# A change to a kernel

A Trainium2 kernel in raw Bass. Each change is traced through the code before it is run; then its result is given, and at the end why.

## The inputs

The reference program's inputs, by name, type and shape:

~~~text
x: float32 [8, 100, 128]
ctx_1024: float32 [8, 1444, 128]
ctxb_2048x8: float32 [8, 1444, 8]
mask_1x1xSxS2_bk0: bool [1, 1, 100, 1444]
g_xattn: float32 [2]
g_ffn: float32 [2]
L0_xattn_Wq: float32 [128, 128]
L0_xattn_bq: float32 [128]
L0_xattn_Wk: float32 [128, 128]
L0_xattn_bk: float32 [128]
L0_xattn_Wv: float32 [128, 128]
L0_xattn_bv: float32 [128]
L0_xattn_Wo: float32 [128, 128]
L0_xattn_bo: float32 [128]
L0_ffn_gate_weight: float32 [64, 128]
L0_ffn_e_bias: float32 [64]
L0_ffn_w1: float32 [64, 64, 128]
L0_ffn_w2: float32 [64, 128, 64]
L0_ffn_w3: float32 [64, 64, 128]
L0_ffn_shared_gate: float32 [128, 128]
L0_ffn_shared_up: float32 [128, 128]
L0_ffn_shared_down: float32 [128, 128]
L1_xattn_Wq: float32 [128, 128]
L1_xattn_bq: float32 [128]
L1_xattn_Wk: float32 [128, 128]
L1_xattn_bk: float32 [128]
L1_xattn_Wv: float32 [128, 128]
L1_xattn_bv: float32 [128]
L1_xattn_Wo: float32 [128, 128]
L1_xattn_bo: float32 [128]
L1_ffn_router_w: float32 [8, 128]
L1_ffn_gate_w: float32 [8, 352, 128]
L1_ffn_up_w: float32 [8, 352, 128]
L1_ffn_down_w: float32 [8, 128, 352]
~~~

## The kernel

This version passes the check below. Parts that the changes do not touch are left out, as marked.

~~~python
from contextlib import ExitStack
import concourse.bass as bass
from concourse import mybir
F32 = mybir.dt.float32
F32R = mybir.dt.float32r
BF16 = mybir.dt.bfloat16
U8 = mybir.dt.uint8
ALU = mybir.AluOpType
ACT = mybir.ActivationFunctionType
AX = mybir.AxisListType.X
B, S, D = 8, 100, 128
NK = 1444
KEY_TILE = 121
KEY_TILES = -(-NK // KEY_TILE)
LAST_ROWS = NK - (KEY_TILES - 1) * KEY_TILE
NKP = KEY_TILES * KEY_TILE
H, DH, G, J = 16, 8, 4, 4
HQ = H * S
GQ = J * S
# ... lines 20 to 22 left out
SCALE = float(DH) ** -0.5
# ... lines 24 to 26 left out
HALF = TOK // 2
HB = B // 2
# ... lines 29 to 32 left out
UNITS0 = E0 // 2 + 1
E1, I1 = 8, 352
UNITS1 = E1 * I1 // 128
# ... lines 36 to 58 stand in the diff
def rows_of(t):
# ... lines 60 to 67 stand in the diff
            "xnT3a_0", "xnT3a_1", "logits1a", "xnT3b", "logits1b", "wT1", "moe_sum1", "y1_0", "y1_1"]
ACT_STEPS = ["root0", "xnT0_0", "xnT0_1", "tanh", "energy_exp",
             "root1a", "xnT1a_0", "xnT1a_1", "router0a", "root1b", "xnT1b", "router0b", "wT0", "yT0",
             "root2", "xnT2_0", "xnT2_1",
             "root3a", "xnT3a_0", "xnT3a_1", "root3b", "xnT3b", "router1", "wT1", "yT1"]
PE_MARK = {name: i + 1 for i, name in enumerate(PE_STEPS)}
ACT_MARK = {name: i + 1 for i, name in enumerate(ACT_STEPS)}
def flamingo(nc, a, out, scratch):
    with ExitStack() as ctx:
        def sb(name, shape, dt=F32):
            return ctx.enter_context(nc.sbuf_tensor(name, shape, dt))
        def sem(name):
            return ctx.enter_context(nc.semaphore(name))
# ... lines 81 to 88 stand in the diff
        ones_f = sb("ones_f", [128, 128])
        zero_b = sb("zero_b", [128, 512], BF16)
        tie_mask = sb("tie_mask", [100, 8, 8])
        gates = sb("gates", [128, 4])
# ... lines 93 to 101 left out
        wr0 = sb("wr0", [128, E0])
        wr1 = sb("wr1", [128, E1])
        ebias = sb("ebias", [100, E0])
# ... lines 105 to 114 left out
        negq = sb("negq", [100, NK], BF16)
# ... lines 116 to 120 left out
        egate = sb("egate", [KEY_TILE, B * KEY_TILES])
        ctxT = [sb(f"ctxT{i}", [128, NKP]) for i in range(2)]
        khi = [sb(f"khi{i}", [128, NK], F32R) for i in range(2)]
        klo = [sb(f"klo{i}", [128, NK], F32R) for i in range(2)]
        kst = [sb(f"kst{i}", [128, G, NK], F32R) for i in range(2)]
        vraw = [sb(f"vraw{i}", [KEY_TILE, V_PER, 128]) for i in range(2)]
        vaug = [sb(f"vaug{i}", [128, KEY_TILES, H * 9 + 24]) for i in range(2)]
        qsel = sb("qsel", [128, G, TOK], F32R)
# ... lines 129 to 137 stand in the diff
        rden = sb("rden", [100, H])
        onorm = sb("onorm", [100, D])
        onormT = sb("onormT", [128, S])
# ... lines 141 to 143 left out
        def over(host, off, shape, dt=F32):
# ... lines 145 to 177 left out
        ps = ctx.enter_context(nc.psum_tensor("ps", [128, 2, 512], F32))
        pm = ctx.enter_context(nc.psum_tensor("pm", [128, 4, 512], F32))
        po = ctx.enter_context(nc.psum_tensor("po", [128, 512], F32))
        pc = ctx.enter_context(nc.psum_tensor("pc", [128, 512], F32))
# ... lines 182 to 190 left out
        dve_done = sem("dve_done")
        act_done = sem("act_done")
        pe_done = sem("pe_done")
# ... lines 194 to 203 stand in the diff
            "gate_ready", "up_ready", "silu_done", "prod_done", "weighted", "h_high", "h_low", "w_high", "w_low",
            "down_done", "w_out")) for l in range(2)]
        for l in range(2):
# ... lines 207 to 212 left out
        def _(dve):
            n = [0]
            def step(ins, name=None):
                n[0] += 1
                ins.then_inc(dve_done, 1)
# ... lines 218 to 220 left out
            def several(instructions, name=None):
                for ins in instructions:
                    n[0] += 1
                    ins.then_inc(dve_done, 1)
# ... lines 225 to 243 left out
            def first_k_low(l):
                for c, (lo, w) in enumerate(CHUNKS):
                    dve.wait_ge(A[l]["khi_ready"], c + 1)
                    nc.vector.scalar_tensor_tensor(klo[0][:, lo:lo + w], first_k_bank[c][:, 0:w], bk[l][:, 0:1],
                                                   khi[0][:, lo:lo + w], ALU.add, ALU.subtract)\
                        .then_inc(A[l]["klo_ready"], 1)
# ... lines 250 to 271 left out
            def energy_gates():
                dve.wait_ge(energy_in, 32 * B)
                en = tmpf[0:KEY_TILE, 0:B * KEY_TILES * 8].rearrange("p (t e) -> p t e", e=8)
                step(nc.vector.scalar_tensor_tensor(en, en, -1.0, en, ALU.mult, ALU.max))
                step(nc.vector.tensor_reduce(egate[:], en, AX, ALU.add))
                step(nc.vector.tensor_scalar(egate[:], egate[:], 10.0 / 8.0, -1.0, ALU.mult, ALU.add), "energy")
                dve.wait_ge(act_done, ACT_MARK["energy_exp"])
# ... lines 279 to 328 stand in the diff
                    nc.vector.reciprocal(rden[:].unsqueeze(2), turned[:, :, DH:DH + 1]).then_inc(s["tail_step"], 1)
                    dve.wait_ge(s["tail_step"], b * TAIL + 1)
                    nc.vector.tensor_tensor(onorm[:].rearrange("q (h d) -> q h d", d=DH), turned[:, :, 0:DH],
                                            rden[:].unsqueeze(2).broadcast_to([S, H, DH]), ALU.mult)\
                        .then_inc(s["onorm_ready"], 1)
                def take_back(b):
                    dve.wait_ge(s["tail_ready"], 3 * b + 2)
                    nc.vector.tensor_copy(onormT[:], pc[:, 0:S]).then_inc(s["onormT_ready"], 1)
# ... lines 337 to 340 left out
                def slots(b):
                    for t in range(KEY_TILES):
                        if b >= 1 and t == TURN_OUT_SLOT + 1:
                            normalise(b - 1)
                        if b >= 1 and t == TURN_BACK_SLOT + 1:
                            take_back(b - 1)
                        if b >= 1 and t == OUT_SLOT + 1:
# ... lines 348 to 363 stand in the diff
                for b in range(1, B - 1):
                    slots(b)
                layer_norm(2 * l + 1, "a")
# ... lines 367 to 369 left out
                dve.wait_ge(s["qstack_ready"], G * B)
                dve.wait_ge(s["pv_done"], KEY_TILES * (B - 1))
# ... lines 372 to 382 left out
            def experts(l):
# ... lines 384 to 394 left out
                units = (UNITS0, UNITS1)[l]
# ... lines 396 to 485 left out
            dve.wait_ge(consts_late, len(CONSTS_LATE) * 16)
# ... lines 487 to 506 left out
        def _(pool):
            nc.gpsimd.memset(maskT_u[:, KEY_TILES - 1, :], 0).then_inc(pool_init, 1)
            nc.gpsimd.memset(tmpf[:], 1.0).then_inc(pool_init, 1)
            for i in range(2):
                nc.gpsimd.memset(ctxT[i][:, NK:NKP], 0.0).then_inc(pool_init, 1)
                nc.gpsimd.memset(vaug[i][:], 1.0).then_inc(pool_init, 1)
                pool.wait_ge(pool_init, 3 * i + 4)
                nc.gpsimd.memset(kst[i][96:128, :, :].bitcast(F32), 1.0).then_inc(pool_init, 1)
                pool.wait_ge(pool_init, 3 * i + 5)
            def attention(l):
                s = A[l]
# ... lines 518 to 527 stand in the diff
                        pool.wait_ge(s["pv_done"], b * KEY_TILES - KEY_TILES)
                    for g in range(G):
                        nc.gpsimd.tensor_tensor(
                            qst[par][0:96, g * GQ:(g + 1) * GQ].rearrange("p (j q) -> p j q", q=S),
                            qsel[0:96, g, bass.ds(b * S, S)].unsqueeze(1).broadcast_to([96, J, S]),
                            head_mask[0:96, :].unsqueeze(2).broadcast_to([96, J, S]),
                            ALU.mult).then_inc(s["qstack_ready"], 1)
                def values(b, c, par):
                    pool.wait_ge(s["vraw_ready"], b * 3 + (c + 1))
                    if c == 0 and not (isinstance(b, int) and b < 2):
                        pool.wait_ge(s["pv_done"], b * KEY_TILES - KEY_TILES)
                    raw = vraw[(c + par) % 2]
                    raw4 = raw[:].rearrange("p t (h e) -> p t h e", e=DH)
                    dst = vaug[par][0:KEY_TILE, c * V_PER:(c + 1) * V_PER, 0:H * 9].rearrange("p t (h e) -> p t h e", e=9)[:, :, :, 0:DH]
                    bias = bv[l][0:KEY_TILE, :].rearrange("p (h e) -> p h e", e=DH).unsqueeze(1)\
                        .broadcast_to([KEY_TILE, V_PER, H, DH])
                    nc.gpsimd.tensor_tensor(raw4 if l else dst, raw4, bias, ALU.add).then_inc(s["v_written"], 1)
                    if l == 1:
                        pool.wait_ge(s["v_written"], b * (3 * ops) + (c * ops + 1))
                        gate = egate[:, bass.ds(b * KEY_TILES + c * V_PER, V_PER)]
                        nc.gpsimd.tensor_tensor(dst, raw4, gate.unsqueeze(2).unsqueeze(3)
# ... lines 549 to 556 stand in the diff
                    pool.wait_ge(pe_done, PE_MARK["y0_1"])
                    for i in range(2):
                        nc.gpsimd.memset(vaug[i][:], 1.0).then_inc(pool_init, 1)
                    pool.wait_ge(pool_init, 12)
# ... lines 561 to 566 stand in the diff
                    pool.wait_ge(dve_done, marks["gate_ready"])
                for c in range(V_CHUNKS):
                    values(0, c, 0)
                pool.wait_ge(s["qsel_in"], 3 * G * 16)
                score_queries(0, 0)
                if l == 0:
                    pool.wait_ge(mask_in, 48)
                    pool.wait_ge(dve_done, marks["any_b"])
                    nc.gpsimd.tensor_scalar(negT[:], maskT_u[:], 1.0, BIG, ALU.subtract, ALU.mult).then_inc(pool_init, 1)
                    pool.wait_ge(pool_init, 9)
                    nc.gpsimd.tensor_tensor(negT[:], negT[:], any_b[0:KEY_TILE, :].unsqueeze(1)
                                            .broadcast_to([KEY_TILE, KEY_TILES, S]), ALU.mult).then_inc(pool_init, 1)
# ... lines 579 to 582 left out
            def experts(l):
                m = M[l]
                def weigh(u, slot):
                    pool.wait_ge(m["wb_in"][slot], landed(u, slot, RING, 16 * SPREADS[l]))
                    for v in range(2):
# ... lines 588 to 590 left out
                        nc.gpsimd.tensor_tensor(hw[v], tu[v], wb[slot][:, v * HALF:(v + 1) * HALF],
                                                ALU.mult).then_inc(m["weighted"], 1)
                units = (UNITS0, UNITS1)[l]
# ... lines 594 to 604 left out
        def _(act):
# ... lines 606 to 637 left out
            def router0(part):
                b0, b1 = PARTS[part]
                act.wait_ge(pe_done, PE_MARK[f"logits0{part}"])
                step(nc.scalar.activation(rsc[:, b0 * E0:b1 * E0], logits_of[part][0:S, 0:(b1 - b0) * E0], ACT.Exp,
                                          scale=-1.0), f"router0{part}")
            def attention(l):
                s = A[l]
                def exp_group(b, t, g):
                    r, n = rows_of(t), (b * KEY_TILES + t) * G + g
                    act.wait_ge(s["scores_ready"], n + 1)
                    if b * KEY_TILES + t >= 2:
                        act.wait_ge(s["pv_done"], b * KEY_TILES + (t - 1))
                    nc.scalar.activation(probs[t % 2][0:r, g * GQ:(g + 1) * GQ], ps[0:r, n % 2, 0:GQ], ACT.Exp,
                                         scale=SCALE).then_inc(s["probs_ready"], 1)
                def k_high(b, c):
# ... lines 653 to 662 stand in the diff
                    nc.scalar.copy(vraw[(c + b) % 2][:].rearrange("p t n -> p (t n)"), pc[0:KEY_TILE, :])\
                        .then_inc(s["vraw_ready"], 1)
                def outputs(b):
                    act.wait_ge(s["pv_done"], b * KEY_TILES + KEY_TILES)
                    if b >= 1:
                        act.wait_ge(s["onorm_ready"], b)
                    nc.scalar.copy(oraw[:], po[:, 0:GQ]).then_inc(s["oraw_ready"], 1)
                def slots(b):
                    for t in range(KEY_TILES):
                        exp_group(b, t, 0)
                        exp_group(b, t, 1)
# ... lines 674 to 679 stand in the diff
                        if b < B - 1 and 0 <= t - V_SLOT < V_CHUNKS:
                            v_raw(b + 1, t - V_SLOT)
                        if b == B - 1:
                            if t == 0:
                                root(2 * l + 1, "a")
                            if t == TURN_SLOT:
                                part_turned(2 * l + 1, 0)
                                part_turned(2 * l + 1, 1)
                            if t == LOGITS_SLOT and l == 0:
# ... lines 689 to 694 stand in the diff
                    step(nc.scalar.activation(egate[:], egate[:], ACT.Exp, scale=-1.0), "energy_exp")
                for b in range(1, B):
                    slots(b)
                outputs(B - 1)
            def weights_high(l, u, slot):
                m = M[l]
                act.wait_ge(m["w_in"][slot], landed(u, slot, RING, 16))
# ... lines 702 to 704 left out
            def silu(l, u, v):
# ... lines 706 to 709 left out
                nc.scalar.activation(sg[v], ps[:, v, 0:HALF], ACT.Silu).then_inc(m["silu_done"], 1)
            def experts(l):
# ... lines 712 to 717 left out
                units = (UNITS0, UNITS1)[l]
# ... lines 719 to 781 left out
        def _(pe):
# ... lines 783 to 787 left out
            def transpose_tokens(p):
                for v in range(2):
                    pe.wait_ge(dve_done, marks[f"xn{p}_{v}"])
                    for b in range(HB):
                        mm = nc.tensor.transpose(ps[:, v, b * 128:b * 128 + S], xn[:, v * HB + b, :], ident[0:S, 0:S])
# ... lines 793 to 798 left out
            def first_k(l):
                s = A[l]
                pe.wait_ge(s["ctx_in"][0], 16)
# ... lines 802 to 804 left out
            def first_v(l):
                s = A[l]
                for c in range(V_CHUNKS):
                    for i in range(V_PER):
                        t = c * V_PER + i
                        mm = nc.tensor.matmul(first_v_bank[c][0:KEY_TILE, i * 128:(i + 1) * 128],
                                              ctxT[0][:, t * KEY_TILE:(t + 1) * KEY_TILE], wv[l][:],
                                              start=True, stop=True)
                    mm.then_inc(s["vproj_done"], 1)
            def turn(p, part):
                b0, b1 = PARTS[part]
                for lo in range(b0, b1, HB):
                    v = (lo - b0) // HB
                    pe.wait_ge(dve_done, marks[f"xn{p}{part}_{v}"])
                    for b in range(lo, min(lo + HB, b1)):
                        dst = pm[:, v, :] if part == "a" else ps[:, 0, :]
                        mm = nc.tensor.transpose(dst[:, (b - lo) * 128:(b - lo) * 128 + S], xn[:, b, :], ident[0:S, 0:S])
                    step(mm, f"xnT{p}{part}" + (f"_{v}" if part == "a" else ""))
            def logits(l, part):
                w, e = ((wr0, E0), (wr1, E1))[l]
                b0, b1 = PARTS[part]
                pe.wait_ge(act_done, ACT_MARK[f"xnT{2 * l + 1}{part}" + ("_1" if part == "a" else "")])
                for b in range(b0, b1):
                    dst, i = (logits_of[part], b - b0) if l == 0 else (logits_at, b)
                    mm = nc.tensor.matmul(dst[0:S, i * e:(i + 1) * e], xnT[:, b * S:(b + 1) * S], w[:],
# ... lines 830 to 836 stand in the diff
                        pe.wait_ge(s["ctx_in"][b % 2], landed(b, b % 2, 2, 16))
# ... lines 838 to 844 stand in the diff
                                     stop=True).then_inc(s["kproj_done"], 1)
                def v_chunk(b, c):
                    if c > 0:
                        pe.wait_ge(s["vraw_ready"], b * 3 + c)
                    elif b < B - 1:
                        pe.wait_ge(s["klo_ready"], b * 3 + 6)
                    else:
                        pe.wait_ge(s["tail_step"], (b - 2) * TAIL + OUT_TAKEN)
                    for i in range(V_PER):
                        t = c * V_PER + i
                        mm = nc.tensor.matmul(pc[0:KEY_TILE, i * 128:(i + 1) * 128],
# ... lines 856 to 884 stand in the diff
                        if l == 0 and b == 0:
# ... lines 886 to 898 stand in the diff
                                              negT[0:r, t, :].unsqueeze(1).broadcast_to([r, J, S]),
                                              start=False, stop=True)
                    mm.then_inc(s["scores_ready"], 1)
                def weigh(b, t):
                    r = rows_of(t)
                    pe.wait_ge(s["probs_ready"], (b * KEY_TILES + t) * G + G)
                    if t == 0:
                        pe.wait_ge(s["v_written"], (b * 3 + 3) * (1, 2)[l])
                        if b >= 1:
                            pe.wait_ge(s["oraw_ready"], b)
                    for g in range(G):
                        for j in range(J):
                            h = J * g + j
                            mm = nc.tensor.matmul(po[32 * j:32 * j + 32, g * S:(g + 1) * S],
                                                  vaug[b % 2][0:r, t, 9 * h:9 * h + 32],
                                                  probs[t % 2][0:r, h * S:(h + 1) * S],
                                                  start=(t == 0 and g == 0), stop=(t == KEY_TILES - 1),
                                                  tile_position=(0, 32 * j), skip_group_check=True)
# ... lines 917 to 923 stand in the diff
                    for g in range(G):
                        mm = nc.tensor.transpose(pc[0:S, g * 128:(g + 1) * 128], oraw[:, g * S:(g + 1) * S], ident[:])
                    mm.then_inc(s["tail_ready"], 1)
                def turn_back(b):
                    pe.wait_ge(s["onorm_ready"], b + 1)
                    nc.tensor.transpose(pc[:, 0:S], onorm[:], ident[0:S, 0:S]).then_inc(s["tail_ready"], 1)
# ... lines 930 to 933 left out
                def beside(b, t):
# ... lines 935 to 940 left out
                    if b < B - 2 and 0 <= t - K_SLOT < 3:
                        k_chunk(b + 2, t - K_SLOT)
                    if b < B - 1 and 0 <= t - V_SLOT < V_CHUNKS:
                        v_chunk(b + 1, t - V_SLOT)
                    if b == B - 1 and t == TURN_SLOT:
                        turn(2 * l + 1, "a")
                    if b == B - 1 and t == LOGITS_SLOT:
# ... lines 948 to 976 stand in the diff
                turn_out(B - 1)
                turn_back(B - 1)
                project(B - 1)
            def experts(l, opening=False):
                m = M[l]
                units = (UNITS0, UNITS1)[l]
                def product(dst, hi, lo, x_high, x_low, alone):
                    for k, (w, x) in enumerate(((hi, x_high), (lo, x_high), (hi, x_low))):
                        mm = nc.tensor.matmul(dst, w, x, start=(alone and k == 0), stop=(alone and k == 2),
# ... lines 986 to 1018 left out
                for v in range(2):
                    mm = nc.tensor.matmul(pm[:, v, 0:HALF], zero_b[:, 0:128], zero_b[:, 0:HALF], start=False, stop=True,
# ... lines 1021 to 1023 left out
                for v in range(2):
                    for b in range(HB):
                        mm = nc.tensor.transpose(ps[0:S, v, b * D:(b + 1) * D], yT[:, (v * HB + b) * S:(v * HB + b + 1) * S],
                                                 ident[:])
                    step(mm, f"y{l}_{v}")
            def weights_across(l, e):
                pe.wait_ge(dve_done, marks[f"weights{l}"])
                w3 = rw[:, 0:B * e].rearrange("p (b e) -> p b e", e=e)
                for b in range(B):
                    mm = nc.tensor.transpose(pm[0:e, b // HB, (b % HB) * 128:(b % HB) * 128 + S], w3[:, b, :],
# ... lines 1034 to 1052 left out
            for b in range(B):
                for c in range(b + 1):
                    mm = nc.tensor.matmul(pc[0:S, b * E0:(b + 1) * E0], (before_b[:] if c == b else ones_b[0:S, 0:S]),
# ... lines 1056 to 1070 left out
        def _(sp):
            sp.dma_start(xres[:], a["x"].rearrange("b q d -> q b d")).then_inc(x_in, 16)
            def context(l, b, par):
                s = A[l]
                if not (isinstance(b, int) and b < 2):
                    sp.wait_ge(s["vproj_done"], b * 3 - 3)
                sp.dma_start(ctxT[par][:, 0:NK], a["ctxT"][bass.ds(b, 1)].rearrange("a p n -> p (a n)"))\
                    .then_inc(s["ctx_in"][par], 16)
            def stack(l, b, par):
                s = A[l]
                sp.wait_ge(s["klo_ready"], b * 3 + 3)
                if not (isinstance(b, int) and b < 2):
                    sp.wait_ge(s["pv_done"], b * KEY_TILES - KEY_TILES)
                for g in range(G):
# ... lines 1085 to 1091 stand in the diff
                                    ("bo", bo)):
                    tile_of[f"{name}{l}"] = tiles[l]
            context(0, 0, 0)
            for name in CONSTS_EARLY:
                sp.dma_start(tile_of[name][:], a[name]).then_inc(consts_early, 16)
            sp.dma_start(mask_u[:], a["mask"]).then_inc(mask_in, 16)
            sp.wait_ge(pool_init, 1)
# ... lines 1099 to 1101 left out
            sp.dma_start(maskT_u[0:LAST_ROWS, KEY_TILES - 1, :], a["maskT"][full:NK]).then_inc(mask_in, 16)
            for name in CONSTS_LATE:
                sp.dma_start(tile_of[name][:], a[name]).then_inc(consts_late, 16)
            sp.wait_ge(pool_init, 2)
            context(0, 1, 1)
            def energies():
                en = tmpf[0:KEY_TILE, 0:B * KEY_TILES * 8].rearrange("p (b t e) -> p b t e", b=B, e=8)
                for b in range(B):
                    sp.dma_start(en[:, b, 0:KEY_TILES - 1, :],
                                 a["ctxb"][b, 0:full].rearrange("(t p) e -> p t e", p=KEY_TILE)).then_inc(energy_in, 16)
                    sp.dma_start(en[0:LAST_ROWS, b, KEY_TILES - 1, :], a["ctxb"][b, full:NK]).then_inc(energy_in, 16)
            def attention(l):
                stack(l, 0, 0)
                for part, tile, mark in ((0, qhi, "qhi"), (1, qhi, "qhi"), (2, qlo, "q_ready")):
                    sp.wait_ge(dve_done, marks[f"{mark}{l}"])
                    for g in range(G):
                        sp.dma_start(qsel[32 * part:32 * part + 32, g, :].bitcast(F32),
                                     tile[32 * g:32 * g + 32, :].bitcast(F32)).then_inc(A[l]["qsel_in"], 16)
                if l == 0:
# ... lines 1121 to 1133 stand in the diff
                def weights(u, slot):
                    if not (isinstance(u, int) and u < RING):
                        sp.wait_ge(m["w_low"], u - (RING - 1))
                    sp.dma_start(wts[slot][:], a[f"experts{l}"][bass.ds(u, 1)].rearrange("a p c n -> p (a c) n"))\
                        .then_inc(m["w_in"][slot], 16)
                def spread(u, slot):
                    if not (isinstance(u, int) and u < RING):
                        sp.wait_ge(m["weighted"], u * 2 - (2 * RING - 2))
# ... lines 1142 to 1146 left out
                    else:
                        sp.dma_start(wb[slot][:], scratch[1][bass.ds(u * 16, 16), :].unsqueeze(1)
                                     .broadcast_to([16, 8, TOK])).then_inc(m["wb_in"][slot], 16)
                for u in range(RING):
                    weights(u, u)
                sp.wait_ge(act_done, ACT_MARK[f"wT{l}"])
                if l == 0:
                    sp.dma_start(scratch[0][0:E0, :], wT).then_inc(m["w_out"], 16)
                    sp.dma_start(scratch[0][E0:E0 + 2, :].rearrange("a (b n) -> a b n", n=100),
                                 ones_f[0:2, 0:100].unsqueeze(1).broadcast_to([2, 8, 100])).then_inc(m["w_out"], 16)
                    sp.wait_ge(m["w_out"], 32)
                else:
                    per = UNITS1 * STRETCHES[1] // E1
                    sp.dma_start(scratch[1].rearrange("(e s) t -> e s t", s=per),
                                 wT[0:E1, :].unsqueeze(1).broadcast_to([E1, per, TOK])).then_inc(m["w_out"], 16)
                    sp.wait_ge(m["w_out"], 16)
# ... lines 1163 to 1178 left out
            sp.wait_ge(dve_done, marks["moe_out1_1"])
            sp.dma_start(out.rearrange("b q d -> q b d"), xres[:]).then_inc(out_done, 16)
            sp.wait_ge(out_done, 16)
_IN = ["x", "ctxT", "ctxb", "mask", "maskT", "experts0", "experts1"] + CONSTS_EARLY + CONSTS_LATE
def kernel(**inputs):
# ... lines 1184 to 1186 left out
    i = {k: np.asarray(v) for k, v in inputs.items()}
    a = {"x": i["x"], "ctxT": i["ctx_1024"].transpose(0, 2, 1), "ctxb": i["ctxb_2048x8"]}
    mask = i["mask_1x1xSxS2_bk0"][0, 0]
    a["mask"], a["maskT"] = mask, mask.T
    f = np.float32
# ... lines 1192 to 1199 stand in the diff
    for l in range(2):
        w = {n: i[f"L{l}_xattn_W{n}"] for n in "qkvo"}
        if l == 0:
            w = {n: m.T for n, m in w.items()}
# ... lines 1204 to 1233 left out
~~~

## The check

Each version is built for the chip and then run in the instruction-level simulator with its race detector on. The run must end, and the outputs must be finite and agree with the reference within bounds. A version can fail by a data race, a semaphore race, a deadlock, NaN or inf, wrong values, a read of memory that it has not written, or a refusal by the build. The simulator fills memory that was never written with NaN and refuses most reads of bytes that still belong to an earlier tile.

## Change 1, to the kernel above

~~~diff
--- before.py
+++ after.py
@@ -36,23 +36,16 @@
 STRETCHES = [128 // F0, 16]
 SPREADS = [2, 1]
 RING = 4
-MAX_ROWS = [S, 128]
-MAX_BLOCKS = [H, -(-HQ // 128)]
-MAX_FIRST = [[i * S for i in range(H)], [min(i * 128, HQ - 128) for i in range(MAX_BLOCKS[1])]]
 MAX_W = 482
 MAX_STARTS = [0, MAX_W, NK - MAX_W]
-MAX_UNITS = [[], []]
-for h in range(0, H, 2):
-    MAX_UNITS[0] += [[(h, 0), (h, 1)], [(h + 1, 0), (h + 1, 1)], [(h, 2), (h + 1, 2)]]
-every = [(i, c) for i in range(MAX_BLOCKS[1]) for c in range(3)]
-MAX_UNITS[1] = [every[k:k + 2] for k in range(0, len(every), 2)]
-UNITS_PER_SLOT = [[2, 2, 2, 2, 3, 2, 2, 2, 3, 3, 1, 0], [2, 2, 2, 2, 2, 2, 2, 2, 2, 1, 1, 0]]
-UNIT_SLOTS = [[range(sum(m[:t]), sum(m[:t + 1])) for t in range(KEY_TILES)] for m in UNITS_PER_SLOT]
-TURN_OUT_SLOT, TURN_BACK_SLOT, OUT_SLOT, K_SLOT, V_SLOT, ROW_SLOT = 1, 2, 3, 4, 7, KEY_TILES - 1
-FIRST_K_AFTER, FIRST_K_TAKEN = [3, 7, 11], [5, 9, 13]
-NEGM_WRITES = [[(J * g, J * g + J, S, 0) for g in range(G)],
-               [(0, 4, 128, 0), (4, 7, 128, 0), (7, 10, 128, 0), (10, 12, 128, 0),
-                (12, 13, HQ - 12 * 128, 13 * 128 - HQ)]]
+MAX_PAIR, MAX_THIRD, MAX_CHUNK = range(3)
+MAX_QUADS = [[q for j in range(J) for q in ((MAX_PAIR, j, 0), (MAX_PAIR, j, 2), (MAX_THIRD, j, 2))],
+             [(MAX_CHUNK, j, c) for j in range(J) for c in range(3)]]
+QUADS = len(MAX_QUADS[0])
+QUADS_AHEAD = 2
+ROW_SLOT = QUADS - QUADS_AHEAD
+TURN_OUT_SLOT, TURN_BACK_SLOT, OUT_SLOT, K_SLOT, V_SLOT = 1, 2, 3, 4, 7
+FIRST_K_AFTER, FIRST_K_TAKEN = [1, 3, 5], [2, 4, 6]
 TAIL, OUT_TAKEN = 2, 2
 PARTS = {"a": (0, 6), "b": (6, 8)}
 TURN_SLOT, LOGITS_SLOT = 4, 6
@@ -60,8 +53,8 @@
     return KEY_TILE if t < KEY_TILES - 1 else LAST_ROWS
 def landed(n, slot, ring, each):
     return n * (each // ring) + (each - slot * (each // ring))
-CONSTS_EARLY = ["wk0", "bk0", "wv0", "ident", "wq0", "bq0", "head16_mask"]
-CONSTS_LATE = ["head_mask", "bv0", "max_mask", "gates", "wo0", "bo0", "before", "tie_mask", "wr0", "ebias",
+CONSTS_EARLY = ["wk0", "bk0", "wv0", "ident", "wq0", "bq0", "head4_mask"]
+CONSTS_LATE = ["head_mask", "bv0", "gates", "wo0", "bo0", "before", "tie_mask", "wr0", "ebias",
                "wk1", "bk1", "wv1", "wq1", "bq1", "bv1", "wo1", "bo1", "wr1"]
 PE_STEPS = ["xnT0_0", "xnT0_1", "any_b", "q0_0", "q0_1",
             "xnT1a_0", "xnT1a_1", "logits0a", "xnT1b", "logits0b", "ranks", "wT0", "moe_sum0", "y0_0", "y0_1", "xnT2_0", "xnT2_1", "q1_0", "q1_1",
@@ -81,8 +74,7 @@
         ident = sb("ident", [128, 128])
         ident_b = sb("ident_b", [128, 128], BF16)
         head_mask = sb("head_mask", [128, J])
-        head16_mask = sb("head16_mask", [128, H])
-        max_mask = sb("max_mask", [128, H])
+        head4_mask = sb("head4_mask", [128, J])
         before = sb("before", [100, S])
         before_b = sb("before_b", [100, S], BF16)
         ones_b = sb("ones_b", [128, 128], BF16)
@@ -129,9 +121,10 @@
         qhi = sb("qhi", [128, TOK], F32R)
         qlo = sb("qlo", [128, TOK], F32R)
         qst = [sb(f"qst{i}", [128, HQ], F32R) for i in range(2)]
-        qbd = [sb(f"qbd{i}", [128, HQ], F32R) for i in range(2)]
+        qbd = [sb(f"qbd{i}", [128, GQ], F32R) for i in range(2)]
         mx_part = sb("mx_part", [128, H * 3])
-        negm = sb("negm", [128, 128])
+        rowmax = sb("rowmax", [100, 128])
+        mrow = sb("mrow", [H, S], F32R)
         junk = sb("junk", [100, 2, 2, MAX_W], BF16)
         probs = [sb(f"probs{i}", [KEY_TILE, HQ]) for i in range(2)]
         oraw = sb("oraw", [128, GQ])
@@ -194,10 +187,10 @@
         pool_init = sem("pool_init")
         A = [dict((n, sem(f"{n}{l}")) for n in (
             "scores_ready", "probs_ready", "pv_done", "oraw_ready", "chunk_ready", "max_taken", "tail_ready",
-            "khi_ready", "klo_ready", "vraw_ready", "v_written", "qstack_ready", "qbd_ready", "negm_ready",
+            "khi_ready", "klo_ready", "vraw_ready", "v_written", "qstack_ready", "qbd_ready", "mrow_ready",
             "maxrow_ready", "kproj_done", "vproj_done", "onorm_ready", "onormT_ready", "tail_step", "rowmax_ready")) for l in range(2)]
         for l in range(2):
-            for n in ("ctx_in", "kstack_in"):
+            for n in ("ctx_in", "kstack_in", "mrow_in"):
                 A[l][n] = [sem(f"{n}{l}_{i}") for i in range(2)]
             A[l]["qsel_in"] = sem(f"qsel_in{l}")
         M = [dict((n, sem(f"m{n}{l}")) for n in (
@@ -279,50 +272,41 @@
                 step(nc.vector.tensor_scalar(egate[:], egate[:], 1.0, None, ALU.add))
                 step(nc.vector.reciprocal(egate[:], egate[:]), "gate_ready")
             several([nc.vector.memset(ones_b[:], 1.0), nc.vector.memset(ones_f[:], 1.0), nc.vector.memset(zero_b[:], 0.0),
-                     nc.vector.memset(negm[:], 0.0), nc.vector.memset(mx_part[:], 0.0)])
+                     nc.vector.memset(rowmax[:], 0.0), nc.vector.memset(mx_part[:], 0.0)])
             dve.wait_ge(x_in, 16)
             layer_norm(0)
             def attention(l):
-                s, units, blocks, rows = A[l], MAX_UNITS[l], MAX_BLOCKS[l], MAX_ROWS[l]
+                s = A[l]
+                parts = mx_part[0:S, :].rearrange("q (g j c) -> q g j c", j=J, c=3)
                 def k_low(b, c):
                     lo, w = CHUNKS[c]
                     dve.wait_ge(s["khi_ready"], b * 3 + (c + 1))
                     nc.vector.scalar_tensor_tensor(klo[b % 2][:, lo:lo + w], pc[:, 0:w], bk[l][:, 0:1],
                                                    khi[b % 2][:, lo:lo + w], ALU.add, ALU.subtract)\
                         .then_inc(s["klo_ready"], 1)
-                def unit_max(b, u):
-                    n, items = b * len(units) + u, units[u]
-                    bank = pm[0:rows, n % 2 * 2:n % 2 * 2 + 2, 0:MAX_W]
-                    dve.wait_ge(s["chunk_ready"], n + 1)
-                    if l == 1:
-                        i, c = items[0]
-                        nc.vector.tensor_reduce(mx_part[0:rows, i * 3 + c:i * 3 + c + len(items)], bank[:, 0:len(items), :],
-                                                AX, ALU.max).then_inc(s["max_taken"], 1)
-                    elif items[0][1] == 0:
-                        h = items[0][0]
-                        mask = negq[:, 0:2 * MAX_W].rearrange("q (c n) -> q c n", n=MAX_W)
-                        nc.vector.tensor_tensor_reduce(junk[:, n % 2], bank, mask, 1.0, -3e38, ALU.add, ALU.max,
-                                                       mx_part[0:S, h * 3:h * 3 + 1]).then_inc(s["max_taken"], 1)
-                    else:
-                        for j, (h, c) in enumerate(items):
-                            ins = nc.vector.tensor_tensor_reduce(junk[:, n % 2, j, :], bank[:, j, :], negq[:, NK - MAX_W:NK],
-                                                                 1.0, -3e38, ALU.add, ALU.max,
-                                                                 mx_part[0:S, h * 3 + 1:h * 3 + 2])
+                def quad_max(b, k):
+                    n, (kind, j, x) = b * QUADS + k, MAX_QUADS[l][k]
+                    for i in range(2):
+                        bank = pm[0:S, 2 * i:2 * i + 2, 0:MAX_W]
+                        dve.wait_ge(s["chunk_ready"], 2 * n + i + 1)
+                        if kind == MAX_CHUNK:
+                            ins = nc.vector.tensor_reduce(parts[:, 2 * i:2 * i + 2, j, x], bank, AX, ALU.max)
+                        elif kind == MAX_PAIR:
+                            mask = negq[:, 0:2 * MAX_W].rearrange("q (c n) -> q c n", n=MAX_W)
+                            ins = nc.vector.tensor_tensor_reduce(junk[:, i], bank, mask, 1.0, -3e38, ALU.add, ALU.max,
+                                                                 parts[:, x + i, j, 0:1])
+                        else:
+                            for g in (2 * i, 2 * i + 1):
+                                ins = nc.vector.tensor_tensor_reduce(junk[:, i, g % 2, :], pm[0:S, g, 0:MAX_W],
+                                                                     negq[:, NK - MAX_W:NK], 1.0, -3e38, ALU.add, ALU.max,
+                                                                     parts[:, g, j, 1:2])
                         ins.then_inc(s["max_taken"], 1)
                 def row_max(b):
-                    parts = mx_part[0:rows, 0:blocks * 3].rearrange("p (h c) -> p h c", c=3)[:, :, 0:(2, 3)[l]]
-                    dve.wait_ge(s["max_taken"], (b + 1) * len(units))
-                    nc.vector.tensor_reduce(negm[0:rows, 96:96 + blocks], parts, AX, ALU.max)\
-                        .then_inc(s["rowmax_ready"], 1)
-                    dve.wait_ge(s["maxrow_ready"], b + 1)
-                    if b >= 2:
-                        dve.wait_ge(s["pv_done"], (b - 1) * KEY_TILES)
-                    for lo, hi, w, off in NEGM_WRITES[l]:
-                        nc.vector.tensor_tensor(qst[b % 2][96:128, lo * rows:lo * rows + (hi - lo) * w]
-                                                .rearrange("p (h q) -> p h q", q=w),
-                                                pc[96:128, off:off + w].unsqueeze(1).broadcast_to([32, hi - lo, w]),
-                                                max_mask[96:128, lo:hi].unsqueeze(2).broadcast_to([32, hi - lo, w]),
-                                                ALU.mult).then_inc(s["negm_ready"], 1)
+                    dve.wait_ge(s["max_taken"], 2 * QUADS * (b + 1))
+                    if b >= 1:
+                        dve.wait_ge(s["maxrow_ready"], b)
+                    nc.vector.tensor_reduce(rowmax[:, 0:H], mx_part[0:S, :].rearrange("q (h c) -> q h c", c=3)[:, :, 0:(2, 3)[l]],
+                                            AX, ALU.max).then_inc(s["rowmax_ready"], 1)
                 def normalise(b):
                     turned = pc[0:S, :].rearrange("q (h e) -> q h e", e=32)
                     dve.wait_ge(s["tail_ready"], 3 * b + 1)
@@ -348,16 +332,23 @@
                             add_out(b - 1)
                         if 0 <= b < B - 2 and 0 <= t - K_SLOT - 1 < 3:
                             k_low(b + 2, t - K_SLOT - 1)
-                        for u in UNIT_SLOTS[l][t]:
-                            unit_max(b + 1, u)
-                            if b < 0 and u in FIRST_K_TAKEN:
-                                k_low(1, FIRST_K_TAKEN.index(u))
-                    row_max(b + 1)
+                        if t == ROW_SLOT and b < B - 1:
+                            row_max(b + 1)
+                        if t < ROW_SLOT and b < B - 1:
+                            quad_max(b + 1, QUADS_AHEAD + t)
+                        if t >= ROW_SLOT and b < B - 2:
+                            quad_max(b + 2, t - ROW_SLOT)
                 dve.wait_ge(act_done, ACT_MARK["tanh"])
                 step(nc.vector.tensor_scalar(wo[l][:], wo[l][:], tgates[:, l:l + 1], None, ALU.mult))
                 step(nc.vector.scalar_tensor_tensor(xres[:], bo[l][0:S, :].unsqueeze(1).broadcast_to([S, B, D]),
                                                     tgates[0:S, l:l + 1], xres[:], ALU.mult, ALU.add))
-                slots(-1)
+                for k in range(QUADS):
+                    quad_max(0, k)
+                    if k in FIRST_K_TAKEN:
+                        k_low(1, FIRST_K_TAKEN.index(k))
+                row_max(0)
+                for k in range(QUADS_AHEAD):
+                    quad_max(1, k)
                 slots(0)
                 if l == 0:
                     energy_gates()
@@ -518,10 +509,10 @@
                 ops = (1, 2)[l]
                 def max_queries(b):
                     if b >= 2:
-                        pool.wait_ge(s["chunk_ready"], (b - 1) * len(MAX_UNITS[l]))
-                    nc.gpsimd.tensor_tensor(qbd[b % 2][:].rearrange("p (h q) -> p h q", q=S),
-                                            qhi[:, bass.ds(b * S, S)].unsqueeze(1).broadcast_to([128, H, S]),
-                                            head16_mask[:].unsqueeze(2).broadcast_to([128, H, S]),
+                        pool.wait_ge(s["chunk_ready"], (b - 1) * 2 * QUADS)
+                    nc.gpsimd.tensor_tensor(qbd[b % 2][:].rearrange("p (j q) -> p j q", q=S),
+                                            qhi[:, b * S:(b + 1) * S].unsqueeze(1).broadcast_to([128, J, S]),
+                                            head4_mask[:].unsqueeze(2).broadcast_to([128, J, S]),
                                             ALU.mult).then_inc(s["qbd_ready"], 1)
                 def score_queries(b, par):
                     if not (isinstance(b, int) and b < 2):
@@ -549,8 +540,9 @@
                                                 .broadcast_to([KEY_TILE, V_PER, H, DH]), ALU.mult)\
                             .then_inc(s["v_written"], 1)
                 def prep(b, par):
-                    max_queries(b)
                     score_queries(b, par)
+                    if b + 1 < B:
+                        max_queries(b + 1)
                     for c in range(V_CHUNKS):
                         values(b, c, par)
                 if l == 1:
@@ -561,6 +553,7 @@
                 pool.wait_ge(consts_early, len(CONSTS_EARLY) * 16)
                 pool.wait_ge(dve_done, marks[f"qhi{l}"])
                 max_queries(0)
+                max_queries(1)
                 if l == 0:
                     pool.wait_ge(consts_late, len(CONSTS_LATE) * 16)
                 else:
@@ -653,10 +646,15 @@
                     lo, w = CHUNKS[c]
                     act.wait_ge(s["kproj_done"], b * 3 + (c + 1))
                     if b >= 2 and c == 0:
-                        act.wait_ge(s["chunk_ready"], (b - 1) * len(MAX_UNITS[l]))
+                        act.wait_ge(s["chunk_ready"], (b - 1) * 2 * QUADS)
                         act.wait_ge(s["kstack_in"][b % 2], landed(b - 2, b % 2, 2, 192))
                     nc.scalar.activation(khi[b % 2][:, lo:lo + w], pc[:, 0:w], ACT.Identity, bias=bk[l][:, 0:1])\
                         .then_inc(s["khi_ready"], 1)
+                def max_row(b):
+                    act.wait_ge(s["maxrow_ready"], b + 1)
+                    if b >= 1:
+                        act.wait_ge(s["mrow_in"][(b - 1) % 2], landed(b - 1, (b - 1) % 2, 2, 16))
+                    nc.scalar.activation(mrow[:], pc[0:H, 0:S], ACT.Identity, scale=-1.0).then_inc(s["mrow_ready"], 1)
                 def v_raw(b, c):
                     act.wait_ge(s["vproj_done"], b * 3 + (c + 1))
                     act.wait_ge(s["v_written"], (b * 3 + c - 1) * (1, 2)[l])
@@ -674,6 +672,8 @@
                         if b >= 1 and t == 0:
                             outputs(b - 1)
                         exp_group(b, t, 2)
+                        if t == ROW_SLOT and b < B - 1:
+                            max_row(b + 1)
                         exp_group(b, t, 3)
                         if b < B - 2 and 0 <= t - K_SLOT < 3:
                             k_high(b + 2, t - K_SLOT)
@@ -689,6 +689,7 @@
                                 router0("a")
                 for c in range(len(CHUNKS)):
                     k_high(1, c)
+                max_row(0)
                 slots(0)
                 if l == 0:
                     act.wait_ge(dve_done, marks["energy"])
@@ -830,7 +831,7 @@
                                           start=True, stop=True)
                 step(mm, f"logits{l}{part}")
             def attention(l):
-                s, units, rows = A[l], MAX_UNITS[l], MAX_ROWS[l]
+                s = A[l]
                 def k_chunk(b, c):
                     lo, w = CHUNKS[c]
                     if c == 0:
@@ -838,7 +839,7 @@
                         if b >= 3:
                             pe.wait_ge(s["tail_step"], (b - 3) * TAIL + OUT_TAKEN)
                         elif b == 2:
-                            pe.wait_ge(s["negm_ready"], len(NEGM_WRITES[l]))
+                            pe.wait_ge(s["mrow_ready"], 1)
                     else:
                         pe.wait_ge(s["klo_ready"], b * 3 + c)
                     nc.tensor.matmul(pc[:, 0:w], wk[l][:], ctxT[b % 2][:, lo:lo + w], start=True,
@@ -856,29 +857,33 @@
                                               ctxT[b % 2][:, t * KEY_TILE:(t + 1) * KEY_TILE], wv[l][:],
                                               start=True, stop=True)
                     mm.then_inc(s["vproj_done"], 1)
-                def max_unit(b, u):
-                    n, items = b * len(units) + u, units[u]
-                    if u == 0:
+                def max_quad(b, k):
+                    n, (kind, j, x) = b * QUADS + k, MAX_QUADS[l][k]
+                    if k == 0:
                         pe.wait_ge(s["qbd_ready"], b + 1)
                         pe.wait_ge(s["khi_ready"], b * 3 + 3)
                         if b == 0:
                             pe.wait_ge(s["vraw_ready"], 2)
                             pe.wait_ge(s["klo_ready"], 3)
-                    if n >= 2:
-                        pe.wait_ge(s["max_taken"], n - 1)
-                    for j, (i, c) in enumerate(items):
-                        first, lo = MAX_FIRST[l][i], MAX_STARTS[c]
-                        mm = nc.tensor.matmul(pm[0:rows, n % 2 * 2 + j, 0:MAX_W], qbd[b % 2][:, first:first + rows],
-                                              khi[b % 2][:, lo:lo + MAX_W], start=True, stop=True)
-                    mm.then_inc(s["chunk_ready"], 1)
+                    for i, bank in enumerate((0, 2, 1, 3) if kind == MAX_PAIR else (0, 1, 2, 3)):
+                        g, c = (x + bank // 2, bank % 2) if kind == MAX_PAIR else (bank, x)
+                        lo, rows = MAX_STARTS[c], slice(32 * g, 32 * g + 32)
+                        if n >= 1 and i == 0:
+                            pe.wait_ge(s["max_taken"], 2 * n - 1)
+                        if n >= 1 and bank == 2:
+                            pe.wait_ge(s["max_taken"], 2 * n)
+                        mm = nc.tensor.matmul(pm[0:S, bank, 0:MAX_W], qbd[b % 2][rows, j * S:(j + 1) * S],
+                                              khi[b % 2][rows, lo:lo + MAX_W], start=True, stop=True,
+                                              tile_position=(32 * g, 0))
+                        if bank % 2 == 1:
+                            mm.then_inc(s["chunk_ready"], 1)
                 def max_rows(b):
                     pe.wait_ge(s["rowmax_ready"], b + 1)
                     if b >= 1:
                         pe.wait_ge(s["vraw_ready"], b * 3 + 3)
                     else:
                         pe.wait_ge(s["klo_ready"], 6)
-                    nc.tensor.transpose(pc[:, 0:rows], negm[0:rows, :], ident[0:rows, 0:rows])\
-                        .then_inc(s["maxrow_ready"], 1)
+                    nc.tensor.transpose(pc[:, 0:S], rowmax[:], ident[0:S, 0:S]).then_inc(s["maxrow_ready"], 1)
                 def scores(b, t, g):
                     r, n = rows_of(t), (b * KEY_TILES + t) * G + g
                     if t == 0 and g == 0:
@@ -886,13 +891,11 @@
                             pe.wait_ge(pool_init, 10)
                         pe.wait_ge(s["kstack_in"][b % 2], landed(b, b % 2, 2, 192))
                         pe.wait_ge(s["qstack_ready"], b * 4 + 4)
-                    if t == 0:
-                        writes = len(NEGM_WRITES[l])
-                        pe.wait_ge(s["negm_ready"], b * writes + (g + 1 if g < G - 1 else writes))
+                        pe.wait_ge(s["mrow_in"][b % 2], landed(b, b % 2, 2, 16))
                     if n >= 2:
                         pe.wait_ge(s["probs_ready"], n - 1)
-                    mm = nc.tensor.matmul(ps[0:r, n % 2, 0:GQ], kst[b % 2][:, g, t * KEY_TILE:t * KEY_TILE + r],
-                                          qst[b % 2][:, g * GQ:(g + 1) * GQ], start=True, stop=(l == 1))
+                    mm = nc.tensor.matmul(ps[0:r, n % 2, 0:GQ], kst[b % 2][0:97, g, t * KEY_TILE:t * KEY_TILE + r],
+                                          qst[b % 2][0:97, g * GQ:(g + 1) * GQ], start=True, stop=(l == 1))
                     if l == 0:
                         mm = nc.tensor.matmul(ps[0:r, n % 2, 0:GQ].rearrange("p (j q) -> p j q", q=S),
                                               ident_b[0:r, 0:r],
@@ -917,7 +920,7 @@
                     mm.then_inc(s["pv_done"], 1)
                 def turn_out(b):
                     if b < B - 1:
-                        pe.wait_ge(s["negm_ready"], (b + 2) * len(NEGM_WRITES[l]))
+                        pe.wait_ge(s["mrow_ready"], b + 2)
                     else:
                         pe.wait_ge(s["tail_step"], (b - 1) * TAIL + OUT_TAKEN)
                     pe.wait_ge(s["oraw_ready"], b + 1)
@@ -948,29 +951,32 @@
                         logits(l, "a")
                 def slots(b):
                     for t in range(KEY_TILES):
-                        here = list(UNIT_SLOTS[l][t]) if b < B - 1 else []
+                        if t < ROW_SLOT:
+                            quad = (b + 1, QUADS_AHEAD + t) if b < B - 1 else None
+                        else:
+                            quad = (b + 2, t - ROW_SLOT) if b < B - 2 else None
                         scores(b, t, 0)
-                        for u in here[0:1]:
-                            max_unit(b + 1, u)
-                        if b < B - 1 and t == ROW_SLOT:
-                            max_rows(b + 1)
                         scores(b, t, 1)
+                        if quad and l == 0:
+                            max_quad(*quad)
                         if t >= 1:
                             weigh(b, t - 1)
                         elif b >= 1:
                             weigh(b - 1, KEY_TILES - 1)
                         scores(b, t, 2)
-                        for u in here[1:2]:
-                            max_unit(b + 1, u)
+                        if t == ROW_SLOT and b < B - 1:
+                            max_rows(b + 1)
+                        if quad and l == 1:
+                            max_quad(*quad)
                         scores(b, t, 3)
                         beside(b, t)
-                        for u in here[2:]:
-                            max_unit(b + 1, u)
-                for u in range(len(units)):
-                    max_unit(0, u)
-                    if u in FIRST_K_AFTER:
-                        k_chunk(1, FIRST_K_AFTER.index(u))
+                for k in range(QUADS):
+                    max_quad(0, k)
+                    if k in FIRST_K_AFTER:
+                        k_chunk(1, FIRST_K_AFTER.index(k))
                 max_rows(0)
+                for k in range(QUADS_AHEAD):
+                    max_quad(1, k)
                 for b in range(B):
                     slots(b)
                 weigh(B - 1, KEY_TILES - 1)
@@ -1085,7 +1091,11 @@
                     for i, part in enumerate((khi, klo, khi)):
                         sp.dma_start(kst[par][32 * i:32 * i + 32, g, :].bitcast(F32),
                                      part[b % 2][32 * g:32 * g + 32, :].bitcast(F32)).then_inc(s["kstack_in"][par], 16)
-            tile_of = dict(ident=ident, head_mask=head_mask, head16_mask=head16_mask, max_mask=max_mask,
+            def row(l, b):
+                sp.wait_ge(A[l]["mrow_ready"], b + 1)
+                sp.dma_start(qst[b % 2][96:97, :].bitcast(F32),
+                             mrow[:].bitcast(F32)).then_inc(A[l]["mrow_in"][b % 2], 16)
+            tile_of = dict(ident=ident, head_mask=head_mask, head4_mask=head4_mask,
                            before=before, tie_mask=tie_mask, gates=gates, wr0=wr0, wr1=wr1, ebias=ebias)
             for l in range(2):
                 for name, tiles in (("wq", wq), ("wk", wk), ("wv", wv), ("wo", wo), ("bq", bq), ("bk", bk), ("bv", bv),
@@ -1121,13 +1131,14 @@
                     energies()
                 context(l, 2, 0)
                 stack(l, 1, 1)
+                row(l, 0)
                 context(l, 3, 1)
-                for i in range((B - 4) // 2):
-                    for k in range(2):
-                        stack(l, i * 2 + (2 + k), k)
-                        context(l, i * 2 + (4 + k), k)
-                stack(l, B - 2, 0)
-                stack(l, B - 1, 1)
+                row(l, 1)
+                for b in range(2, B):
+                    stack(l, b, b % 2)
+                    if b + 2 < B:
+                        context(l, b + 2, b % 2)
+                    row(l, b)
             def experts(l):
                 m = M[l]
                 units = (UNITS0, UNITS1)[l]
@@ -1192,8 +1203,7 @@
     row = np.arange(128)
     a["ident"] = np.eye(128, dtype=f)
     a["head_mask"] = ((row[:, None] % 32 // DH == np.arange(J)) & (row[:, None] < 96)).astype(f)
-    a["head16_mask"] = (row[:, None] // DH == np.arange(H)).astype(f)
-    a["max_mask"] = -(row[:, None] - 96 == np.arange(H)).astype(f)
+    a["head4_mask"] = (row[:, None] % 32 // DH == np.arange(J)).astype(f)
     a["before"] = (row[:S, None] < row[:S]).astype(f)
     a["tie_mask"] = np.ascontiguousarray(np.broadcast_to((np.arange(8) < np.arange(8)[:, None]).astype(f), (S, 8, 8)))
     a["gates"] = np.broadcast_to(np.concatenate([i["g_xattn"], i["g_ffn"]]), (128, 4))
~~~

### Trace

1. Hunks in order.
 - Constants: units of two banks become quads of four. `QUADS` = 12, `ROW_SLOT` = 10, and `FIRST_K_*` move.
 - Masks: `head16_mask` and `max_mask` go and `head4_mask` comes.
 - Tiles: `qbd` shrinks to 400 columns, `negm` goes, `rowmax` and `mrow` come.
 - Semaphores: `negm_ready` becomes `mrow_ready`, and `mrow_in` is a pair per layer.
 - DVE: `quad_max`, a new `row_max`, and a new schedule over `pm`, `mx_part` and `junk`.
 - Pool: `max_queries` runs one batch further ahead.
 - ACT: `max_row` reads `pc` and writes `mrow`.
 - PE: `max_quad` with row tiles, `max_rows`, `scores` with K = 97, and the `turn_out` wait.
 - SP: `row` copies `mrow` into partition 96 of `qst`, and the loop is rewritten.
 - Host: the new mask.

2. Do PE and DVE agree on the quads? Layer 0 has, for each j, (PAIR,j,0), (PAIR,j,2), (THIRD,j,2), so 12. PAIR with x=0 visits banks 0,2,1,3 with g=0,1,0,1 and c=0,0,1,1. DVE reads banks 0:2 into `parts[:, 0, j, 0:1]` and banks 2:4 into `parts[:, 1, j, 0:1]`, which matches. x=2 gives g=2,3. THIRD puts g in bank g, starting at column 962, and DVE uses `negq[:, NK - MAX_W:NK]` and slot 1. Layer 1 fills c=0..2 from banks 2i, 2i+1. The final reduce takes 2 or 3 entries per head, and h = 4g+j matches `"q (g j c)"`. The mask `row % 32 // DH == j` selects head 4g+j inside rows 32g..32g+31. The values agree.

3. Can PE overwrite a bank still being read? Quad n waits `max_taken` 2n-1 before its first bank; that is the first half of quad n-1. Before bank 2 it waits 2n, the second half. For n=1 these are 1 and 2; for n=12, 23 and 24; for n=95, 189 and 190. In PAIR order bank 2 comes second and still waits first. The `chunk_ready` increments sit on banks 1 and 3; MATMULs complete in program order, so bank 0 is complete at the first and bank 2 at the second. DVE waits 2n+1 and 2n+2. Every row tile of a quad has its own bank, which meets the Trainium skill's PSUM rule on row tiles. At n=0 the unchanged waits on `vraw_ready` 2 and `klo_ready` 3 precede all four banks. The owners of the opening banks are in lines left out.

4. Operands. K=32 at partitions 0/32/64/96 with `tile_position=(32 * g, 0)` matches the start partitions, and the output starts at partition 0 with 482 columns, inside one bank. `scores` uses 97 partitions starting at 0. `kst` row 96 holds 1.0 and `qst` row 96 holds -max, so one row replaces the selected sum.

5. Opening order. PE issues quads 0,1, `k_chunk(1,0)`, 2,3, `k_chunk(1,1)`, which waits `klo_ready` 4. DVE gives 4 after quad 2. `k_chunk(1,2)` after quad 5 needs 5, given after quad 4. `k_low(1,2)` after quad 6 needs `khi_ready` 6, and ACT has `k_high(1,2)` waiting only for PE. `max_rows(0)` needs `klo_ready` 6 and `rowmax_ready` 1. Quads (1,0) and (1,1) need `qbd_ready` 2, given by `max_queries(1)` before Pool's late waits. No cycle.

6. Steady order. In slots(b), t=0..9 take quads 2..11 of b+1, and t=10,11 take quads 0,1 of b+2. These need `khi_ready` 3(b+2)+3, met by `k_high(b+2)` at t=4..6. They also need `qbd_ready` b+3, from `prep(b+1)`. For b=0, `max_queries(2)` waits `chunk_ready` 24, met in the opening. For b=1, `prep(2)` first waits `pv_done` 12, met in slots(1) t=0, then 48, met in slots(0). At b=6 the guards drop batch 8, and `prep(7)` drops `max_queries(8)`. The Pool loop itself is in lines left out. Against the quads' reads, reuse of `qbd` and `khi` is closed by the 24(b-1) waits.

7. Bank `pc`. Tail at t=1..3, keys 4..6, values 7..9, maxima at 10. `max_rows(b+1)` waits `vraw_ready` 3(b+1)+3. Next writer is `turn_out(b)` in slots(b+1), waiting `mrow_ready` b+2, which is exactly `max_row(b+1)`. `k_chunk(2,0)` waits `mrow_ready` 1. ACT sits at `max_row` before group 3 of t=10; PE has issued groups 0..2 and needs only exp through group 1 for group 3. Closed by these counts.

8. Does the row DMA overwrite or hang? `row` has no wait on `pv_done`. For b≥2 the preceding `stack` on SP waits `pv_done` 12(b-1), so batch b-2 has been weighed and its scores read. `landed` gives 16,16,32,32 for b=0..3. `max_row(b)` waits for `row(b-1)` to land before rewriting `mrow`. SP before `row(b)`: `stack(b)` can pass in slots(b-1) t=0, and `context(b+2)` needs `vproj_done` 3b+3, reached in slots(b-1) t=9. `row(1)` stands before `stack(2)`, whose `pv_done` 12 comes only after `scores(1,0,0)`. That order is the one needed, so there is no hang.

9. Shapes of that DMA: destination [1,1600], source [16,100]. Does the builder take unequal shapes with equal counts? The printed `wb` copy sends `[16, 8, TOK]` into a tile sliced elsewhere with only two dims, so unequal views are already in use. Row-major order gives h*100+q, the column order of `qst`.

10. `rowmax` is overwritten only after `maxrow_ready` b, and its columns past 16 were memset to zero. `mx_part` is more delicate. In layer 0, PE issues `max_quad(b+2, 0)` before `max_rows(b+1)`, so `chunk_ready` does not imply that `row_max(b+1)` has read `mx_part`. The write by `quad_max(b+2, 0)` follows that read on the same DVE queue with no semaphore. It is a write after a read, not a read after a write. The Trainium skill calls the DVE queue strict FIFO and says the next op normally does not start until the pipe empties; its stale case is a read after a write. The later op writes its accumulator after streaming 964 elements. In layer 1 and in the opening `max_rows` comes first, so PE's wait on `rowmax_ready` closes it. The read after write, `mx_part` into `row_max`, has `max_taken` 24(b+1).

11. `junk[:, i]` is rewritten each quad. Quad n+1's chunk requires `max_taken` 2n+1 for i=0 and 2n+2 for i=1, so the previous write is complete. The two THIRD instructions use different halves. Aliases made by `over` are left out and nothing printed hosts one on `qbd` or `negm`. SBUF use falls.

12. Weighing: counts, banks, values and order agree. The riskiest new access is the `mx_part` overwrite in layer 0, closed only by DVE queue order; a detector that demands a semaphore there would report a data race. Next is the DMA into `qst[b % 2][96:97, :]`, closed by the `pv_done` wait in `stack` and by PE's `mrow_in` wait. The forecast is a pass.

Verdict before the run: it passes the check (chance of passing: 76 in 100).

### Result

The version failed with a data race.

~~~text
RaceCondition: Single-core race (core 0)
WRITE(mx_part) without proper synchronization with prior op READ(mx_part) which is DVE instruction #189, but this WRITE is only synchronized with DVE instructions through #188.
Prior Instruction I-269 : DVE TensorReduce wait:S[maxrow_ready0]>=1 out=[dt.float32@rowmax_set:[[128, 100], [1, 16]]] in=[dt.float32@mx_part_set:[[48, 100], [3, 16], [1, 2]]] op=AluOpType.max axis=AxisListType.X  update:S[rowmax_ready0]++1
Current Instruction I-271 : DVE TENSOR_TENSOR_REDUCE_ADD_MAX wait:S[chunk_ready0]>=49 out=[dt.bfloat16@junk_set:[[1928, 100], [1, 964]], dt.float32@mx_part_set:[[48, 100], [1, 1]]] in=[dt.float32@pm_set:[[2048, 100], [512, 2], [1, 482]], dt.bfloat16@negq_set:[[1444, 100], [1, 964]], -300000000000000000000000000000000000000, 1] isa_opcode=174 verify=True op_name=TENSOR_TENSOR_REDUCE_ADD_MAX rd1_en=True subdim=0 shape=CustomDveShape.TTSS imm2=0.0 row=1 perf_max=0 stateful=False 
~~~

## Trying a fix

Step 10 names this access. I-269 is `row_max(1)` reading `mx_part`, DVE #189; I-271 is `quad_max(2, 0)`, `chunk_ready0` 49. Synchronisation reaches only #188, so DVE must wait for `rowmax_ready` b before batch b's first quad. Inside `quad_max`, the wait covers every call.

~~~diff
--- before.py
+++ after.py
@@ -287,4 +287,6 @@
                 def quad_max(b, k):
                     n, (kind, j, x) = b * QUADS + k, MAX_QUADS[l][k]
+                    if k == 0 and b >= 1:
+                        dve.wait_ge(s["rowmax_ready"], b)
                     for i in range(2):
                         bank = pm[0:S, 2 * i:2 * i + 2, 0:MAX_W]
~~~

`row_max(b - 1)` always stands before `quad_max(b, 0)` on DVE and raises `rowmax_ready` to b, so the new wait orders the overwrite and cannot deadlock. Later quads follow it on the same queue. No count or space changes. The remaining risk is a second fault that the first stop hid, chiefly around the `mrow` copies, the Pool order or layer 1. The printed waits close those, so a pass is likelier. Chance of passing: 84 in 100.

The patched version passed the check.

The run confirms that the wait satisfies the check in both layers; the patched version was not run on a chip. It cures the fault for the check and keeps the quads, row tiles and `row` DMA. In layer 1 and the opening, PE's wait on `rowmax_ready` already gave this order. A wait in `row_max` right after its reduce is another place. The forecast's "The printed waits close those" overreaches for the Pool order, whose loop is left out.

## Why change 1 failed

The rule that decides comes from the message: a DVE write over bytes that an earlier DVE instruction reads needs proper synchronization (a wait or an explicit drain), and queue order does not count. Before the change, `dve.wait_ge(s["maxrow_ready"], b + 1)` stood after the reduce. PE raises that semaphore only after its wait on `rowmax_ready`, so later DVE writes were ordered behind the read. The change moved the wait in front, with value `b`.

On the chip, the Trainium skill's PSUM page calls the queue strict FIFO, and its VectorE page measures stale data for a read after a write. This write emerges after 964 elements have streamed, behind a reduce of 32.

On a chip. Only the checker objects to this; by the code and the pages no harm to the result on a chip follows (not run).

The trace in hindsight. Step 10 reached the exact pair and the exact PE order, then closed it: "It is a write after a read, not a read after a write." It assumed that the checker accepts DVE queue order for that case.

The diff held a clue. The old `row_max` waited on DVE for `maxrow_ready` b + 1 after the reduce. The new one waits before it, and the step never listed that lost wait. Printed code also guards DVE against its own instruction, as with `tail_step` between `reciprocal` and the multiply, though that is a read after write.

Step 12 named this access as the riskiest and even described the failure, yet forecast a pass. Its "order agree" is false for layer 0 under the check. The deciding counts in steps 3 and 7 hold.

To carry over. When a change moves a wait from behind a VectorE read to in front of it, trace whether the next VectorE write to those bytes still waits on something that follows the read, separately for each PE issue order. Between two VectorE instructions this race detector does not accept queue order alone, even for a write after a read.
